# A change to a kernel

A Trainium2 kernel in Tile for eight cores. Each change is traced through the code before it is run; then its result is given, and at the end why.

## The inputs

From the reference program:

~~~python
kernel_name = 'mk_decoder_postln_d1_seqx_r2_754a04'
~~~

The reference program's inputs, by name, type and shape, before any split over the cores:

~~~text
x: bfloat16 [4, 2048, 512]
ctx_1024: bfloat16 [4, 154, 512]
fside_1x16xSxS2_0: bfloat16 [1, 16, 2048, 154]
L0_attn_Wq: bfloat16 [512, 512]
L0_attn_Wk: bfloat16 [512, 512]
L0_attn_fc1_w: bfloat16 [16, 1]
L0_attn_fc1_b: bfloat16 [16]
L0_attn_fc2_w: bfloat16 [512, 16]
L0_attn_fc2_b: bfloat16 [512]
L0_xattn_w_out: bfloat16 [512, 512]
L0_ffn_W_in: bfloat16 [512, 2048]
L0_ffn_b_in: bfloat16 [2048]
L0_ffn_W_out: bfloat16 [2048, 512]
L0_ffn_b_out: bfloat16 [512]
~~~

## The kernel

This version passes the check below. Lines that stand in the diff are not repeated here, as marked.

~~~python
import math
import ml_dtypes
import numpy as np
import concourse.bass as bass
from concourse import mybir
from concourse.libnrt import (
    PhysicalAddress,
    get_dma_mask_from_physical,
    logical_to_physical_core_id,
)
ENG = mybir.EngineType
BF = mybir.dt.bfloat16
F32 = mybir.dt.float32
I16 = mybir.dt.int16
ACTF = mybir.ActivationFunctionType
ALU = mybir.AluOpType
AX = mybir.AxisListType
PSUM = bass.MemoryType.PSUM
D = 512
NT = 8
NK = 154
HD = 32
GW = 4 * NK
VW = 4 * (HD + 1)
GP = 640
FF = 2048
WCOLS = 2056
QMAX = 32767.0
EPS = 1e-5
SQRT_FMAX = float(np.float32(1.8446742e19))
ALL = [list(range(8))]
def input_shard_spec():
    eight = ("core_a", "core_b", "hbm")
    return {
        "x": (("core_a", "core_b"), None, None),
        "ctx_1024": (("core_a", "core_b"), None, None),
        "L0_ffn_W_in": (None, eight),
        "L0_ffn_W_out": (eight, None),
    }
def _tables():
    bf = ml_dtypes.bfloat16
    inv = np.float32(32.0) ** (-np.arange(0, D, 2, dtype=np.float32) / np.float32(D))
    ang = np.arange(2048, dtype=np.float32)[:, None] * inv[None, :].astype(np.float32)
    trig = np.stack([np.cos(ang.astype(np.float64)), np.sin(ang.astype(np.float64))])
    trig = trig.reshape(2, 2, 4, 2, 128, 2, 128)
    trig = trig.transpose(3, 6, 1, 0, 5, 2, 4).reshape(2, 128, 2, 2, 2, 512)
    low = np.arange(128)[None, :] <= np.arange(128)[:, None]
    causal = np.where(low, 0.0, -1e30)
    other = np.zeros((2, 128, 128), np.float32)
    other[0] = -1e30
    vinit = np.zeros((128, 4, 5, VW), np.float32)
    for pos in range(GW):
        vinit[pos % 128, :, pos // 128, (pos // NK) * 33 + 32] = 1.0
    consts = np.stack([np.eye(128), causal], axis=1)
    return trig.astype(bf), consts.astype(bf), other.astype(bf), vinit.astype(bf)
def _rank_address(arm, r):
    phys = logical_to_physical_core_id(
        arm.logical - arm.logical % 8 + r, arm.node_id_4, trn_type="TRN2"
    )
    return PhysicalAddress.from_phys(phys, node_id=arm.node_id_4)
def _send(cc, arm, r, dst, src, sem):
    to = _rank_address(arm, r)
    mask = get_dma_mask_from_physical(arm.pa.phys, to.phys)
    cc.remote_dma(
        dst, src, remote_sem=sem, pid=to.pnc, routing_id=to.rid, dma_engine_mask=mask
    )
    return bin(mask).count("1")
def _arrivals(arm, r, ranks):
    to = _rank_address(arm, r).phys
    return sum(
        bin(get_dma_mask_from_physical(_rank_address(arm, k).phys, to)).count("1") for k in ranks
    )
def kernel(tc, ins, outs):
    nc = tc.nc
    x_in = ins["x"]
    ctx_in = ins["ctx_1024"]
    fs = ins["fside_1x16xSxS2_0"]
    out = outs[0]
    trig_np, consts_np, other_np, vinit_np = _tables()
    trig_d = nc.inline_tensor(trig_np, name="trig_tab")
    consts_d = nc.inline_tensor(consts_np, name="consts_tab")
    other_d = nc.inline_tensor(other_np, name="other_tab")
    vinit_d = nc.inline_tensor(vinit_np, name="vinit_tab")
    eye32_d = nc.inline_tensor(np.eye(128, dtype=np.float32), name="eye32_tab")
    pid = nc.sync.partition_id()
    h = nc.sync.snap(pid % 2)
    const = tc.alloc_tile_pool(name="const", bufs=1)
    small = tc.alloc_tile_pool(name="small", bufs=6)
    consts = const.tile([128, 2, 128], BF, name="consts")
    ident, causal = consts[:, 0], consts[:, 1]
    other = const.tile([128, 128], BF, name="other")
    ident32 = const.tile([128, 128], F32, name="ident32")
    f1b = const.tile([128, 48], F32, name="f1b")
    f1bf = const.tile([128, 48], BF, name="f1bf")
    b1 = const.tile([48, 1], F32, name="b1")
    b1bf = const.tile([48, 1], BF, name="b1bf")
    fc2T = const.tile([48, D], BF, name="fc2T")
    Kbd = const.tile([128, 4, GW], BF, name="Kbd")
    Vblk = const.tile([128, 4, 5, VW], BF, name="Vblk")
# ... lines 100 to 107 stand in the diff
    ones1 = const.tile([1, 128], BF, name="ones1")
    ones32 = const.tile([1, 128], F32, name="ones32")
    mhalf = const.tile([128, 1], F32, name="mhalf")
    oparts = const.tile([128, NT, 2], F32, name="oparts")
    ocol = const.tile([128, NT], F32, name="ocol")
    rsc = const.tile([128, 3, NT], F32, name="rsc")
    hT = const.tile([48, 1024], BF, name="hT")
# ... lines 115 to 153 stand in the diff
    nc.vector.memset(ones1[:], 1.0)
# ... lines 155 to 316 stand in the diff
        r = [rsc[:, j, i : i + 1] for j in range(3)]
        nc.vector.tensor_scalar(r[2], ocol[:, i : i + 1], 1.0, 1e37, ALU.max, ALU.min)
        nc.vector.reciprocal(r[0], r[2])
        nc.vector.tensor_scalar(r[2], r[0], SQRT_FMAX, None, ALU.mult)
# ... lines 321 to 327 stand in the diff
            t = i0 + j
# ... lines 329 to 342 stand in the diff
        nc.vector.scalar_tensor_tensor(
            v[:], pa[:], 1.0, x_own[:, t], ALU.mult, ALU.add, accum_out=st[:, 0:1]
        )
        sc, lim, eps = (rsc[:, j, t : t + 1] for j in range(3))
        nc.vector.tensor_scalar(st[:, 1:2], st[:, 0:1], -1.0 / D, None, ALU.mult)
        nc.vector.tensor_scalar(st[:, 3:4], st[:, 1:2], sc, None, ALU.mult)
# ... lines 349 to 383 stand in the diff
                lg[:, b, 0 : 2 * NK], ident,
                bt[:, 4 * g + 2 * b : 4 * g + 2 * b + 2, :].rearrange("p a k -> p (a k)"),
                start=True, stop=False,
            )
        for b in range(2):
            nc.tensor.matmul(
                lg[:, b, 0 : 2 * NK], x1T[:, t, g, :], Kbd[:, g, b * 2 * NK : (b + 1) * 2 * NK],
                start=False, stop=True,
            )
        nm = nms[u] = small.tile([128, 2, 2], BF, name="nm")
        nc.vector.tensor_reduce(
            nm[:], lg[:, :, 0 : 2 * NK].rearrange("p b (a k) -> p b a k", a=2), AX.X, ALU.max, negate=True
        )
    def unit_exp(u):
        lg, nm = lgs.pop(u), nms.pop(u)
        for b in range(2):
            nc.tensor.matmul(
                lg[:, b, 0 : 2 * NK].rearrange("p (a k) -> p a k", a=2), ident,
                nm[:, b, :].unsqueeze(2).broadcast_to([128, 2, NK]),
                start=False, stop=True, skip_group_check=True,
            )
        nc.scalar.activation(
            Pb[u % 3][:, 0:GW].rearrange("p (b k) -> p b k", b=2), lg[:, :, 0 : 2 * NK],
# ... lines 407 to 413 stand in the diff
        nc.scalar.copy(PT[:], pt[:, 0:5, :])
    def unit_pv(u):
        t, g = divmod(u, 4)
# ... lines 417 to 423 stand in the diff
        rc = small.tile([128, 4], F32, name="rc")
        nc.vector.reciprocal(rc[:], pv4[:, :, 32])
        nc.vector.tensor_tensor(
# ... lines 427 to 443 stand in the diff
        nc.vector.tensor_add(v[:], po[:], x1[:, t])
        bs = small.tile([128, 6], F32, name="bs")
        nc.vector.bn_stats(bs[:], v[:])
# ... lines 447 to 503 stand in the diff
        sc = const.tile([128, 1], F32, name="mx_sc" + tag)
# ... lines 505 to 595 stand in the diff
~~~

## The check

Each version is built for the chip and then run in the instruction-level simulator with its race detector on. The run must end, and the outputs must be finite and agree with the reference within bounds. A version can fail by a data race, a semaphore race, a deadlock, NaN or inf, wrong values, a read of memory that it has not written, or a refusal by the build. The simulator fills memory that was never written with NaN and refuses most reads of bytes that still belong to an earlier tile. Tile gives a tile its slot at its first write; tiles of one tag take their slots in the order in which the code first writes them, while other ready work may be reordered; a deadlock over slots is found when the kernel is built.

## Change 1, to the kernel above

~~~diff
--- before.py
+++ after.py
@@ -100,8 +100,6 @@
     wout = const.tile([128, 4, D], BF, name="wout")
     wg = const.tile([128, 8, WCOLS], BF, name="wg")
     x_own = const.tile([128, NT, D], BF, name="x_own")
-    x2 = const.tile([128, NT, D], BF, name="x2")
-    x2T = const.tile([128, 4, 1024], BF, name="x2T")
     binb = const.tile([128, 16], F32, name="binb")
     binbf = const.tile([128, 16], BF, name="binbf")
     boutr = const.tile([1, D], BF, name="boutr")
@@ -115,39 +113,48 @@
     amx = const.tile([128, NT], F32, name="amx")
     wam = const.tile([128, 4], F32, name="wam")
     wsc = const.tile([128, 4], F32, name="wsc")
+    wq_n = const.tile([128, 2, 4, D], BF, name="slot_a")
+    xT = const.tile([128, 4, 1024], BF, name="slot_b")
+    warm = const.tile([128, 512], BF, name="warm")
     xs1 = tc.alloc_tile_pool(name="xs1", bufs=1)
     x1 = xs1.tile([128, NT, D], BF, name="x1")
     x1T = xs1.tile([128, NT, 4, 128], BF, name="x1T")
+    s2 = tc.alloc_tile_pool(name="s2", bufs=2)
+    biasp = tc.alloc_tile_pool(name="biasp", bufs=3)
     s1 = tc.alloc_tile_pool(name="s1", bufs=1)
     s1w = tc.alloc_tile_pool(name="s1w", bufs=2)
     trig = s1.tile([128, 2, 2, 2, 512], BF, name="trig")
-    wq_n = s1.tile([128, 2, 4, D], BF, name="wq_n")
     wT = s1.tile([128, 2, 4, D], BF, name="wT")
-    xT = s1.tile([128, 4, 1024], BF, name="xT")
     kT = s1.tile([128, 2, 4, 512], BF, name="kT")
     kTo = s1.tile([128, 2, 4, 512], BF, name="kTo")
     qT = s1.tile([128, 4, 1024], BF, name="qT")
     ctxn = s1.tile([128, 2, D], BF, name="ctxn")
     fc2n = s1.tile([128, 4, 16], BF, name="fc2n")
-    wqp = tc.alloc_tile_pool(name="wqp", bufs=1)
-    winn = wqp.tile([128, 4, 256], BF, name="winn")
-    woutn = wqp.tile([128, 2, D], BF, name="woutn")
-    wsend = wqp.tile([128, WCOLS], BF, name="wsend")
+    winn = s1.tile([128, 4, 256], BF, name="winn")
+    woutn = s1.tile([128, 2, D], BF, name="woutn")
+    wsend = s1.tile([128, WCOLS], BF, name="wsend")
+    wirow = s1.tile([128, 2, D], BF, name="wirow")
+    wi16 = s1.tile([128, 4, D], I16, name="wi16")
+    wiq = s1.tile([128, 2, D], BF, name="wiq")
+    ps = tc.alloc_tile_pool(name="ps", bufs=2, space=PSUM)
+    fsv = fs[0].rearrange("a (i h p) k -> h i p a k", h=2, p=128)
+    bias_t = {}
+    def load_bias(t):
+        bt = biasp.tile([128, 16, NK], BF, name="bias")
+        nc.sync.dma_start(bt[:], fsv[bass.ds(h, 1), t].squeeze(0))
+        bias_t[t] = bt
     xv = x_in[0].rearrange("(i h p) d -> h p i d", h=2, p=128)
+    trig_v = trig_d[:, :, :, :, :, :]
+    nc.scalar.dma_start(wq_n[:, 0], ins["L0_attn_Wk"][:, :].rearrange("(m p) d -> p m d", p=128))
     nc.sync.dma_start(consts[:], consts_d[:, :, :])
     nc.sync.dma_start(x_own[:, 0:4], xv[bass.ds(h, 1), :, 0:4].squeeze(0))
-    nc.sync.dma_start(wq_n[:, 0], ins["L0_attn_Wk"][:, :].rearrange("(m p) d -> p m d", p=128))
-    nc.sync.dma_start(trig[:, 0], trig_d[:, :, :, :, :, :][bass.ds(h, 1), :, 0].squeeze(0))
+    nc.sync.dma_start(trig[:, 0], trig_v[bass.ds(h, 1), :, 0].squeeze(0))
     nc.sync.dma_start(x_own[:, 4:8], xv[bass.ds(h, 1), :, 4:8].squeeze(0))
-    nc.sync.dma_start(trig[:, 1], trig_d[:, :, :, :, :, :][bass.ds(h, 1), :, 1].squeeze(0))
     nc.sync.dma_start(wq_n[:, 1], ins["L0_attn_Wq"][:, :].rearrange("(m p) d -> p m d", p=128))
+    nc.sync.dma_start(trig[:, 1], trig_v[bass.ds(h, 1), :, 1].squeeze(0))
     nc.sync.dma_start(other[:], other_d[:, :, :][bass.ds(h, 1)].squeeze(0))
-    nc.sync.dma_start(ident32[:], eye32_d[:, :])
-    nc.sync.dma_start(winn[:], ins["L0_ffn_W_in"][:, :].rearrange("(k p) f -> p k f", p=128))
-    nc.sync.dma_start(woutn[:], ins["L0_ffn_W_out"][:, :].rearrange("(k p) f -> p k f", p=128))
-    nc.sync.dma_start(Vblk[:], vinit_d[:, :, :, :])
-    nc.sync.dma_start(wout[:], ins["L0_xattn_w_out"][:, :].rearrange("(k p) f -> p k f", p=128))
-    nc.vector.memset(ctxn[:], 0.0)
+    nc.vector.memset(warm[:], 0.0)
+    nc.vector.memset(ctxn[:, 1], 0.0)
     nc.vector.memset(f1bf[:], 0.0)
     nc.vector.memset(b1bf[:], 1.0)
     nc.vector.memset(fc2T[:], 0.0)
@@ -155,162 +162,129 @@
     nc.vector.memset(ones32[:], 1.0)
     nc.vector.memset(mhalf[:], -0.5)
     nc.vector.memset(Kbd[:], 0.0)
-    nc.gpsimd.dma_start(ctxn[:, 0], ctx_in[0, 0:128, :])
-    nc.gpsimd.dma_start(ctxn[0 : NK - 128, 1], ctx_in[0, 128:NK, :])
-    nc.gpsimd.dma_start(fc2n[:], ins["L0_attn_fc2_w"][:, :].rearrange("(m p) j -> p m j", p=128))
+    Pb = [s2.tile([128, GP], BF, name="P%d" % k, bufs=1) for k in range(3)]
+    for p in Pb:
+        nc.vector.memset(p[:, GW:GP], 0.0)
+    nc.sync.dma_start(ctxn[:, 0], ctx_in[0, 0:128, :])
+    nc.sync.dma_start(ctxn[0 : NK - 128, 1], ctx_in[0, 128:NK, :])
+    nc.sync.dma_start(fc2n[:], ins["L0_attn_fc2_w"][:, :].rearrange("(m p) j -> p m j", p=128))
     f1row = ins["L0_attn_fc1_w"][:, :].rearrange("j o -> o j")
-    nc.gpsimd.dma_start(f1bf[:, 0:16], f1row.broadcast_to([128, 16]))
-    nc.gpsimd.dma_start(f1bf[:, 32:48], f1row.broadcast_to([128, 16]))
+    nc.sync.dma_start(f1bf[:, 0:16], f1row.broadcast_to([128, 16]))
+    nc.sync.dma_start(f1bf[:, 32:48], f1row.broadcast_to([128, 16]))
     b1col = ins["L0_attn_fc1_b"][:].unsqueeze(1)
-    nc.gpsimd.dma_start(b1bf[0:16], b1col)
-    nc.gpsimd.dma_start(b1bf[32:48], b1col)
-    nc.gpsimd.dma_start(binbf[:], ins["L0_ffn_b_in"][:].rearrange("(f p) -> p f", p=128))
-    nc.gpsimd.dma_start(boutr[:], ins["L0_ffn_b_out"][:].unsqueeze(0))
-    for hh in range(4):
-        lo = hh * NK
-        while lo < (hh + 1) * NK:
-            hi = min((hh + 1) * NK, (lo // 128 + 1) * 128)
-            c, p0, n = lo // 128, lo % 128, hi - lo
-            src = ctx_in[0, lo - hh * NK : hi - hh * NK, :].rearrange("k (g a d) -> k g a d", g=4, a=4)
-            nc.gpsimd.dma_start(
-                Vblk[p0 : p0 + n, :, c, hh * 33 : hh * 33 + 32], src[:, :, hh, :]
-            )
-            lo = hi
-    ps1 = tc.alloc_tile_pool(name="ps1", bufs=2, space=PSUM)
+    nc.sync.dma_start(b1bf[0:16], b1col)
+    nc.sync.dma_start(b1bf[32:48], b1col)
+    nc.sync.dma_start(fc2T[16:17, :], ins["L0_attn_fc2_b"][:].unsqueeze(0))
+    nc.sync.dma_start(ident32[:], eye32_d[:, :])
+    nc.sync.dma_start(Vblk[:], vinit_d[:, :, :, :])
+    load_bias(0)
+    nc.sync.dma_start(wout[:], ins["L0_xattn_w_out"][:, :].rearrange("(k p) f -> p k f", p=128))
+    load_bias(1)
+    nc.sync.dma_start(winn[:], ins["L0_ffn_W_in"][:, :].rearrange("(k p) f -> p k f", p=128))
+    nc.sync.dma_start(woutn[:], ins["L0_ffn_W_out"][:, :].rearrange("(k p) f -> p k f", p=128))
+    load_bias(2)
+    nc.sync.dma_start(binbf[:], ins["L0_ffn_b_in"][:].rearrange("(f p) -> p f", p=128))
+    nc.sync.dma_start(boutr[:], ins["L0_ffn_b_out"][:].unsqueeze(0))
+    def load_values():
+        for hh in range(4):
+            lo = hh * NK
+            while lo < (hh + 1) * NK:
+                hi = min((hh + 1) * NK, (lo // 128 + 1) * 128)
+                c, p0, n = lo // 128, lo % 128, hi - lo
+                src = ctx_in[0, lo - hh * NK : hi - hh * NK, :].rearrange("k (g a d) -> k g a d", g=4, a=4)
+                nc.gpsimd.dma_start(
+                    Vblk[p0 : p0 + n, :, c, hh * 33 : hh * 33 + 32], src[:, :, hh, :]
+                )
+                lo = hi
+    def big(name="lg"):
+        return ps.tile([128, 2, 512], F32, name=name, bufs=3)
+    def evac(dst, src, eng):
+        if eng == 0:
+            nc.vector.tensor_copy(dst, src)
+        else:
+            nc.scalar.copy(dst, src)
     def transpose_to(dst, srcs, eng):
         n = len(srcs)
-        pt = ps1.tile([128, 8, 128], BF, name="ptr")
+        pt = ps.tile([128, 8, 128], BF, name="pm")
         for j, s in enumerate(srcs):
             nc.tensor.transpose(pt[:, j, :], s, ident)
-        if eng == 0:
-            nc.vector.tensor_copy(dst, pt[:, 0:n, :])
-        else:
-            nc.scalar.copy(dst, pt[:, 0:n, :])
-    def weight_T(w):
+        evac(dst, pt[:, 0:n, :], eng)
+    def warm_up(n):
+        pw = big()
+        for j in range(n):
+            nc.tensor.matmul(pw[:, j % 2], warm[:, 0:128], warm[:], start=True, stop=True)
+    def weight_T(w, engs):
         for kt in range(0, 4, 2):
             transpose_to(
                 wT[:, w, kt : kt + 2, :].rearrange("p a (m c) -> p (a m) c", m=4),
                 [wq_n[:, w, m, (kt + a) * 128 : (kt + a + 1) * 128] for a in range(2) for m in range(4)],
-                kt // 2,
+                engs[kt // 2],
             )
-    def x_T(n):
+    def x_T(n, engs):
         for kt in range(0, 4, 2):
             transpose_to(
                 xT[:, kt : kt + 2, n * 512 : (n + 1) * 512].rearrange("p a (i c) -> p a i c", i=4),
                 [x_own[:, n * 4 + i, (kt + a) * 128 : (kt + a + 1) * 128] for a in range(2) for i in range(4)],
-                kt // 2,
+                engs[kt // 2],
             )
     def project(w, n, dst):
         cs = slice(n * 512, (n + 1) * 512)
         for mp in range(2):
             raw = s1w.tile([128, 2, 512], BF, name="raw")
+            pp = big()
             for half in range(2):
                 m = mp + 2 * half
-                pp = ps1.tile([128, 512], F32, name="pp")
                 for kt in range(4):
                     nc.tensor.matmul(
-                        pp[:], wT[:, w, kt, m * 128 : (m + 1) * 128], xT[:, kt, cs],
+                        pp[:, half], wT[:, w, kt, m * 128 : (m + 1) * 128], xT[:, kt, cs],
                         start=kt == 0, stop=kt == 3,
                     )
-                nc.scalar.copy(raw[:, half], pp[:])
-            co, si = trig[:, n, 0, mp], trig[:, n, 1, mp]
-            ta = s1w.tile([128, 512], BF, name="ta")
-            tb = s1w.tile([128, 512], BF, name="tb")
-            nc.vector.tensor_mul(ta[:], raw[:, 0], co)
-            nc.vector.tensor_mul(tb[:], raw[:, 1], si)
-            nc.vector.tensor_sub(dst[:, mp], ta[:], tb[:])
-            ta = s1w.tile([128, 512], BF, name="ta")
-            tb = s1w.tile([128, 512], BF, name="tb")
-            nc.vector.tensor_mul(ta[:], raw[:, 1], co)
-            nc.vector.tensor_mul(tb[:], raw[:, 0], si)
-            nc.vector.tensor_add(dst[:, mp + 2], ta[:], tb[:])
-    with tc.collective(replica_groups=ALL, shared_outs=[kTo[:], wg[:]], sems=3) as cc:
-        x_T(0)
-        weight_T(0)
-        for n in range(2):
-            if n == 1:
-                x_T(1)
-            project(0, n, kT[:, n])
-            for arm in tc.SwitchCoreId([ENG.Pool], n=256):
-                _send(cc, arm, (arm.logical % 8) ^ 1, kTo[:, n], kT[:, n], cc.sems[n])
-        for n in range(2):
-            cc.wait_inc(cc.sems[n], 16, acquire=[kTo[:, n]])
-        weight_T(1)
-        for n in range(2):
-            project(1, n, qT[:, :, n * 512 : (n + 1) * 512])
+            nc.scalar.copy(raw[:], pp[:])
+            co, si = (trig[:, n, j, mp].unsqueeze(1).broadcast_to([128, 2, 512]) for j in range(2))
+            ta = s1w.tile([128, 2, 512], BF, name="ta")
+            tb = s1w.tile([128, 2, 512], BF, name="tb")
+            nc.vector.tensor_mul(ta[:], raw[:], co)
+            nc.vector.tensor_mul(tb[:], raw[:], si)
+            nc.vector.tensor_sub(dst[:, mp], ta[:, 0], tb[:, 1])
+            nc.vector.tensor_add(dst[:, mp + 2], ta[:, 1], tb[:, 0])
+    def prepare_fc():
         nc.vector.tensor_copy(f1b[:], f1bf[:])
         nc.vector.tensor_copy(b1[:], b1bf[:])
         nc.vector.tensor_copy(binb[:], binbf[:])
-        wirow = wqp.tile([128, 2, D], BF, name="wirow")
-        for f in range(2):
-            transpose_to(wirow[:, f, :].rearrange("p (k c) -> p k c", k=4),
-                         [winn[:, kt, f * 128 : (f + 1) * 128] for kt in range(4)], 0)
-        for f in range(2):
-            nc.vector.tensor_reduce(wam[:, f : f + 1], wirow[:, f], AX.X, ALU.max, apply_absolute_value=True)
-            nc.vector.tensor_reduce(wam[:, 2 + f : 3 + f], woutn[:, f], AX.X, ALU.max, apply_absolute_value=True)
-        nc.vector.tensor_scalar(wam[:], wam[:], 1e-8, None, ALU.max)
-        nc.vector.reciprocal(wsc[:], wam[:])
-        nc.vector.tensor_scalar(wsc[:], wsc[:], 127.0, None, ALU.mult)
-        wi16 = wqp.tile([128, 4, D], I16, name="wi16")
-        wiq = wqp.tile([128, 2, D], BF, name="wiq")
-        for f in range(2):
-            nc.vector.tensor_scalar(wi16[:, f], wirow[:, f], wsc[:, f : f + 1], 127.0, ALU.mult, ALU.min)
-            nc.vector.tensor_scalar(wi16[:, 2 + f], woutn[:, f], wsc[:, 2 + f : 3 + f], 127.0, ALU.mult, ALU.min)
-        nc.vector.tensor_copy(wiq[:], wi16[:, 0:2])
-        nc.vector.tensor_copy(wsend[:, 1024:2048].rearrange("p (f d) -> p f d", f=2), wi16[:, 2:4])
-        for kt in range(4):
-            transpose_to(
-                wsend[:, kt * 256 : (kt + 1) * 256].rearrange("p (f c) -> p f c", f=2),
-                [wiq[:, f, kt * 128 : (kt + 1) * 128] for f in range(2)], 0,
-            )
-        nc.vector.tensor_scalar(
-            wsend[:, 2048:2056].bitcast(F32), wam[:], 1.0 / 127.0, None, ALU.mult
-        )
-        inc = cc.remote_dma_broadcast_einops(wg[:], wsend[:], remote_sem=cc.sems[2], repeat="R p f -> S p R f")
-        cc.wait_inc(cc.sems[2], inc, acquire=[wg[:]])
-    wqp.release()
-    biasp = tc.alloc_tile_pool(name="biasp", bufs=3)
-    fsv = fs[0].rearrange("a (i h p) k -> h i p a k", h=2, p=128)
-    bias_t = {}
-    def load_bias(t):
-        bt = biasp.tile([128, 16, NK], BF, name="bias")
-        nc.sync.dma_start(bt[:], fsv[bass.ds(h, 1), t].squeeze(0))
-        bias_t[t] = bt
-    for base in (0, 32):
-        pt = ps1.tile([128, 8, 128], BF, name="ptr")
+        pt = ps.tile([128, 8, 128], BF, name="pm")
         for m in range(4):
             nc.tensor.transpose(pt[0:16, m, :], fc2n[:, m, :], ident)
-        nc.vector.tensor_copy(fc2T[base : base + 16, :].rearrange("p (m c) -> p m c", m=4), pt[0:16, 0:4, :])
-    nc.sync.dma_start(fc2T[16:17, :], ins["L0_attn_fc2_b"][:].unsqueeze(0))
-    for c in range(2):
-        n = 128 if c == 0 else NK - 128
-        pt = ps1.tile([128, 8, 128], BF, name="ptr")
-        for g in range(4):
-            nc.tensor.transpose(pt[:, g, :], ctxn[:, c, g * 128 : (g + 1) * 128], ident)
-        for a in range(4):
-            nc.vector.tensor_copy(
-                Kbd[32 * a : 32 * a + 32, :, a * NK + c * 128 : a * NK + c * 128 + n],
-                pt[32 * a : 32 * a + 32, 0:4, 0:n],
-            )
-    for t in range(3):
-        load_bias(t)
+        for base in (0, 32):
+            nc.scalar.copy(fc2T[base : base + 16, :].rearrange("p (m c) -> p m c", m=4), pt[0:16, 0:4, :])
+    def prepare_keys():
+        for c in range(2):
+            n = 128 if c == 0 else NK - 128
+            pt = ps.tile([128, 8, 128], BF, name="pm")
+            for g in range(4):
+                nc.tensor.transpose(pt[:, g, :], ctxn[:, c, g * 128 : (g + 1) * 128], ident)
+            for a in range(4):
+                nc.vector.tensor_copy(
+                    Kbd[32 * a : 32 * a + 32, :, a * NK + c * 128 : a * NK + c * 128 + n],
+                    pt[32 * a : 32 * a + 32, 0:4, 0:n],
+                )
     isq = 1.0 / math.sqrt(D)
     def scores(i, whose):
         w = (i + 1) * 128
         keys, mask = ((kT, causal), (kTo, other[:]))[whose]
-        ps = ps1.tile([128, 1024], F32, name="sc")
+        pst = big()
         for n in range((w + 511) // 512):
             c0, c1 = n * 512, min(w, n * 512 + 512)
             for m in range(4):
                 nc.tensor.matmul(
-                    ps[:, c0:c1], qT[:, m, i * 128 : (i + 1) * 128], keys[:, n, m, 0 : c1 - c0],
+                    pst[:, n, 0 : c1 - c0], qT[:, m, i * 128 : (i + 1) * 128], keys[:, n, m, 0 : c1 - c0],
                     start=m == 0, stop=m == 3,
                 )
                 if m == 0 and c1 == w:
-                    nc.tensor.matmul(ps[:, i * 128 : w], ident, mask, start=False, stop=False)
+                    nc.tensor.matmul(pst[:, n, i * 128 - c0 : w - c0], ident, mask, start=False, stop=False)
         junk = s1w.tile([128, 1024], BF, name="junk")
         nc.scalar.activation(
-            junk[:, 0:w], ps[:, 0:w], ACTF.Exp, scale=isq, accum_out=oparts[:, i, whose : whose + 1]
+            junk[:, 0:w], pst[:].rearrange("p a b -> p (a b)")[:, 0:w], ACTF.Exp, scale=isq,
+            accum_out=oparts[:, i, whose : whose + 1],
         )
     def row_scalars(i):
         nc.vector.tensor_add(ocol[:, i : i + 1], oparts[:, i, 0:1], oparts[:, i, 1:2])
@@ -321,7 +295,7 @@
         nc.vector.tensor_mul(r[1], r[2], r[2])
         nc.vector.tensor_scalar(r[2], r[0], r[0], EPS, ALU.mult, ALU.mult)
     def hidden16(i0, k):
-        ph = ps1.tile([128, 512], F32, name="pp")
+        ph = ps.tile([128, 512], F32, name="pm")
         w = k * 128
         for j in range(k):
             dg = s1w.tile([128, 128], F32, name="dg")
@@ -329,14 +303,14 @@
             nc.vector.tensor_scalar(dg[:], ident32[:], ocol[:, t : t + 1], None, ALU.mult)
             nc.tensor.matmul(ph[0:48, j * 128 : (j + 1) * 128], f1b[:], dg[:], start=True, stop=True)
         cs = slice(i0 * 128, i0 * 128 + w)
-        hF = s1w.tile([48, 512], F32, name="hF")
-        hH = s1w.tile([48, 512], BF, name="hH")
+        hF = s1w.tile([48, 256], F32, name="hF")
+        hH = s1w.tile([48, 256], BF, name="hH")
         nc.scalar.activation(hT[0:32, cs], ph[0:32, 0:w], ACTF.Relu, bias=b1[0:32])
         nc.scalar.activation(hF[32:48, 0:w], ph[32:48, 0:w], ACTF.Relu, bias=b1[32:48])
         nc.vector.tensor_copy(hH[32:48, 0:w], hF[32:48, 0:w])
         nc.vector.tensor_sub(hT[32:48, cs], hF[32:48, 0:w], hH[32:48, 0:w])
     def norm1(t):
-        pa = ps1.tile([128, D], F32, name="pp")
+        pa = ps.tile([128, D], F32, name="pm")
         nc.tensor.matmul(pa[:], hT[:, t * 128 : (t + 1) * 128], fc2T[:], start=True, stop=True)
         v = s1w.tile([128, D], F32, name="v")
         st = small.tile([128, 4], F32, name="st")
@@ -349,35 +323,48 @@
         sq = s1w.tile([128, D], BF, name="sq")
         nc.scalar.activation(sq[:], v[:], ACTF.Square, bias=st[:, 3:4], scale=sc, accum_out=st[:, 2:3])
         rs = small.tile([128, 4], F32, name="rs1")
-        nc.vector.tensor_scalar(rs[:, 0:1], st[:, 2:3], 1.0 / D, None, ALU.mult)
-        nc.vector.tensor_add(rs[:, 0:1], rs[:, 0:1], eps)
+        nc.gpsimd.tensor_scalar(rs[:, 0:1], st[:, 2:3], 1.0 / D, eps, ALU.mult, ALU.add)
         nc.gpsimd.tensor_tensor(rs[:, 1:2], rs[:, 0:1], mhalf[:], ALU.pow)
         nc.vector.tensor_scalar(rs[:, 2:3], st[:, 2:3], lim, sc, ALU.is_le, ALU.mult)
-        nc.vector.tensor_mul(rs[:, 3:4], rs[:, 1:2], rs[:, 2:3])
+        return v, st, rs
+    def norm1_end(t, parts):
+        v, st, rs = parts
+        nc.vector.tensor_scalar(rs[:, 3:4], rs[:, 1:2], rs[:, 2:3], None, ALU.mult)
         nc.vector.tensor_scalar(x1[:, t], v[:], st[:, 1:2], rs[:, 3:4], ALU.add, ALU.mult)
-        transpose_to(x1T[:, t], [x1[:, t, k * 128 : (k + 1) * 128] for k in range(4)], 0)
-    for i in range(NT):
-        scores(i, 0)
-    for i in range(NT):
-        scores(i, 1)
-        row_scalars(i)
-        if i % 2:
-            hidden16(i - 1, 2)
-        if i >= 2:
-            norm1(i - 2)
-    norm1(6)
-    norm1(7)
-    ps1.release()
-    s2 = tc.alloc_tile_pool(name="s2", bufs=2)
-    Pb = [s2.tile([128, GP], BF, name="P%d" % k, bufs=1) for k in range(3)]
-    for p in Pb:
-        nc.vector.memset(p[:, GW:GP], 0.0)
-    ps2 = tc.alloc_tile_pool(name="ps2", bufs=2, space=PSUM)
+        transpose_to(x1T[:, t], [x1[:, t, k * 128 : (k + 1) * 128] for k in range(4)], 1)
+    def quant_w(step, cc):
+        if step == 0:
+            transpose_to(wirow[:].rearrange("p f (k c) -> p (f k) c", k=4),
+                         [winn[:, kt, f * 128 : (f + 1) * 128] for f in range(2) for kt in range(4)], 1)
+        elif step == 1:
+            nc.vector.tensor_reduce(wam[:, 0:2], wirow[:], AX.X, ALU.max, apply_absolute_value=True)
+        elif step == 2:
+            nc.vector.tensor_reduce(wam[:, 2:4], woutn[:], AX.X, ALU.max, apply_absolute_value=True)
+            nc.vector.tensor_scalar(wam[:], wam[:], 1e-8, None, ALU.max)
+            nc.vector.reciprocal(wsc[:], wam[:])
+            nc.vector.tensor_scalar(wsc[:], wsc[:], 127.0, None, ALU.mult)
+        elif step == 3:
+            for f in range(2):
+                nc.vector.tensor_scalar(wi16[:, f], wirow[:, f], wsc[:, f : f + 1], 127.0, ALU.mult, ALU.min)
+            nc.scalar.copy(wiq[:], wi16[:, 0:2])
+        elif step == 4:
+            for f in range(2):
+                nc.vector.tensor_scalar(
+                    wi16[:, 2 + f], woutn[:, f], wsc[:, 2 + f : 3 + f], 127.0, ALU.mult, ALU.min
+                )
+            nc.vector.tensor_scalar(wsend[:, 2048:2056].bitcast(F32), wam[:], 1.0 / 127.0, None, ALU.mult)
+            transpose_to(wsend[:, 0:1024].rearrange("p (k c) -> p k c", k=8),
+                         [wiq[:, f, kt * 128 : (kt + 1) * 128] for kt in range(4) for f in range(2)], 1)
+        elif step == 5:
+            nc.vector.tensor_copy(wsend[:, 1024:2048].rearrange("p (f d) -> p f d", f=2), wi16[:, 2:4])
+            return cc.remote_dma_broadcast_einops(
+                wg[:], wsend[:], remote_sem=cc.sems[2], repeat="R p f -> S p R f"
+            )
+    lgs, nms, pts, atts, aTs = {}, {}, {}, {}, {}
     NU = 4 * NT
-    lgs, nms, pts, atts, vs = {}, {}, {}, {}, {}
     def unit_logits(u):
         t, g = divmod(u, 4)
-        lg = lgs[u] = ps2.tile([128, 2, 512], F32, name="lg", bufs=3)
+        lg = lgs[u] = big()
         bt = bias_t[t]
         for b in range(2):
             nc.tensor.matmul(
@@ -407,7 +394,7 @@
             ACTF.Exp, scale=1.0 / math.sqrt(HD),
         )
     def unit_T(u):
-        pt = ps2.tile([128, 8, 128], BF, name="pm")
+        pt = ps.tile([128, 8, 128], BF, name="pm")
         for c in range(5):
             nc.tensor.transpose(pt[:, c, :], Pb[u % 3][:, c * 128 : (c + 1) * 128], ident)
         PT = pts[u] = s2.tile([128, 5, 128], BF, name="PT")
@@ -417,7 +404,7 @@
         PT = pts.pop(u)
         if g == 0:
             atts[t] = s2.tile([128, D], BF, name="att")
-        pv = ps2.tile([128, D], F32, name="pm")
+        pv = ps.tile([128, D], F32, name="pm")
         for c in range(5):
             nc.tensor.matmul(pv[:, 0:VW], PT[:, c, :], Vblk[:, g, c, :], start=c == 0, stop=c == 4)
         pv4 = pv[:, 0:VW].rearrange("p (a e) -> p a e", a=4)
@@ -427,17 +414,16 @@
             atts[t][:, g * 128 : (g + 1) * 128].rearrange("p (a e) -> p a e", a=4),
             pv4[:, :, 0:32], rc[:].unsqueeze(2).broadcast_to([128, 4, 32]), ALU.mult,
         )
-    aTs = {}
     def tile_attT(t):
         att = atts.pop(t)
-        pt = ps2.tile([128, 8, 128], BF, name="pm")
-        for k in range(4):
-            nc.tensor.transpose(pt[:, k, :], att[:, k * 128 : (k + 1) * 128], ident)
         aT = aTs[t] = s2.tile([128, 4, 128], BF, name="aT")
-        nc.vector.tensor_copy(aT[:], pt[:, 0:4, :])
-    def tile_out(t):
+        transpose_to(aT[:], [att[:, k * 128 : (k + 1) * 128] for k in range(4)], 1)
+    def rstd(rs, var):
+        nc.gpsimd.tensor_scalar(rs[:, 0:1], var, EPS, None, ALU.add)
+        nc.gpsimd.tensor_tensor(rs[:, 1:2], rs[:, 0:1], mhalf[:], ALU.pow)
+    def tile_out(t, x2, last):
         aT = aTs.pop(t)
-        po = ps2.tile([128, D], F32, name="pm")
+        po = ps.tile([128, D], F32, name="pm")
         for k in range(4):
             nc.tensor.matmul(po[:], aT[:, k, :], wout[:, k, :], start=k == 0, stop=k == 3)
         v = s2.tile([128, D], F32, name="v")
@@ -447,57 +433,103 @@
         mv = small.tile([128, 2], F32, name="mv")
         nc.vector.bn_aggr(mv[:], bs[:])
         rs = small.tile([128, 2], F32, name="rs")
-        nc.gpsimd.tensor_scalar(rs[:, 0:1], mv[:, 1:2], 1.0, EPS, ALU.mult, ALU.add)
-        nc.gpsimd.tensor_tensor(rs[:, 1:2], rs[:, 0:1], mhalf[:], ALU.pow)
-        nc.gpsimd.tensor_scalar(x2[:, t], v[:], mv[:, 0:1], rs[:, 1:2], ALU.subtract, ALU.mult)
-    def tile_x2T(t):
-        nc.vector.tensor_reduce(amx[:, t : t + 1], x2[:, t], AX.X, ALU.max, apply_absolute_value=True)
-        pt = ps2.tile([128, 8, 128], BF, name="pm")
-        for k in range(4):
-            nc.tensor.transpose(pt[:, k, :], x2[:, t, k * 128 : (k + 1) * 128], ident)
-        nc.vector.tensor_copy(x2T[:, :, t * 128 : (t + 1) * 128], pt[:, 0:4, :])
-    with tc.manual_schedule(engines={ENG.PE}):
-        for s in range(NU + 12):
+        rstd(rs, mv[:, 1:2])
+        if not last:
+            nc.gpsimd.tensor_scalar(x2[:, t], v[:], mv[:, 0:1], rs[:, 1:2], ALU.subtract, ALU.mult)
+            return
+        nc.vector.tensor_scalar(v[:], v[:], mv[:, 0:1], None, ALU.subtract)
+        big_v = small.tile([128, 1], F32, name="big_v")
+        nc.vector.tensor_reduce(big_v[:], v[:], AX.X, ALU.max, apply_absolute_value=True)
+        nc.vector.tensor_scalar(amx[:, t : t + 1], big_v[:], rs[:, 1:2], None, ALU.mult)
+        return v, rs
+    def tile_x2T(t, x2, x2T):
+        transpose_to(x2T[:, :, t * 128 : (t + 1) * 128],
+                     [x2[:, t, k * 128 : (k + 1) * 128] for k in range(4)], 1)
+    order = tc.manual_schedule(engines={ENG.PE, ENG.DVE, ENG.Activation, ENG.Pool})
+    order.__enter__()
+    with tc.collective(replica_groups=ALL, shared_outs=[kTo[:], wg[:]], sems=3) as cc:
+        warm_up(8)
+        weight_T(0, (0, 1))
+        x_T(0, (0, 1))
+        for n in range(2):
+            project(0, n, kT[:, n])
+            for arm in tc.SwitchCoreId([ENG.Pool], n=256):
+                _send(cc, arm, (arm.logical % 8) ^ 1, kTo[:, n], kT[:, n], cc.sems[n])
+            if n == 0:
+                x_T(1, (1, 1))
+        load_values()
+        for n in range(2):
+            cc.wait_inc(cc.sems[n], 16, acquire=[kTo[:, n]])
+        weight_T(1, (1, 1))
+        for n in range(2):
+            project(1, n, qT[:, :, n * 512 : (n + 1) * 512])
+        prepare_fc()
+        n1 = {}
+        for i in range(NT):
+            scores(i, 0)
+            scores(i, 1)
+            if i >= 1:
+                row_scalars(i - 1)
+            if i == 0:
+                prepare_keys()
+            if i >= 2 and i % 2 == 0:
+                hidden16(i - 2, 2)
+            if i >= 4:
+                norm1_end(i - 4, n1.pop(i - 4))
+            if i >= 3:
+                n1[i - 3] = norm1(i - 3)
+        row_scalars(7)
+        x2 = const.tile([128, NT, D], BF, name="slot_a")
+        x2T = const.tile([128, 4, 1024], BF, name="slot_b")
+        extra = {}
+        def at(s, f, *a):
+            extra.setdefault(s, []).append((f, a))
+        at(0, hidden16, 6, 2)
+        for s, t in ((1, 5), (3, 6), (5, 7)):
+            at(s, lambda t: n1.__setitem__(t, norm1(t)), t)
+        for s, t in ((0, 4), (2, 5), (4, 6), (6, 7)):
+            at(s, lambda t: norm1_end(t, n1.pop(t)), t)
+        sent = []
+        for k in range(6):
+            at(9 + 2 * k, lambda k: sent.append(quant_w(k, cc)), k)
+        late = []
+        for t in range(NT):
+            at(4 * t + 7, tile_attT, t)
+            at(4 * t + 8, lambda t: late.append(tile_out(t, x2, t == NT - 1)), t)
+            if t < NT - 1:
+                at(4 * t + 12, lambda t: nc.vector.tensor_reduce(
+                    amx[:, t : t + 1], x2[:, t], AX.X, ALU.max, apply_absolute_value=True), t)
+                at(4 * t + 12, tile_x2T, t, x2, x2T)
+        for s in range(NU + 5):
+            if 0 <= s - 2 < NU:
+                unit_T(s - 2)
             if s < NU:
-                if s % 4 == 0 and s // 4 + 2 < NT and s >= 4:
+                if s % 4 == 0 and s >= 4 and s // 4 + 2 < NT:
                     load_bias(s // 4 + 2)
                 unit_logits(s)
             if 0 <= s - 1 < NU:
                 unit_exp(s - 1)
-            if 0 <= s - 2 < NU:
-                unit_T(s - 2)
             if 0 <= s - 3 < NU:
                 unit_pv(s - 3)
-            if s >= 7 and (s - 7) % 4 == 0 and (s - 7) // 4 < NT:
-                tile_attT((s - 7) // 4)
-            if s >= 8 and (s - 8) % 4 == 0 and (s - 8) // 4 < NT:
-                tile_out((s - 8) // 4)
-            if s >= 11 and (s - 11) % 4 == 0 and (s - 11) // 4 < NT:
-                tile_x2T((s - 11) // 4)
-    ps2.release()
-    s2.release()
-    biasp.release()
-    s1w.release()
-    s1.release()
-    xs1.release()
-    ffn = tc.alloc_tile_pool(name="ffn", bufs=1)
-    fw = tc.alloc_tile_pool(name="fw", bufs=3)
-    ps3 = tc.alloc_tile_pool(name="ps3", bufs=3, space=PSUM)
-    def global_amax(cols, tag):
+            for f, a in extra.get(s, ()):
+                f(*a)
+        cc.wait_inc(cc.sems[2], sent[-1], acquire=[wg[:]])
+    def global_amax(cols, tag, between):
         mine = const.tile([128, 1], F32, name="mx_mine" + tag)
         every = const.tile([128, 8], F32, name="mx_all" + tag)
         nc.vector.tensor_reduce(mine[:], cols, AX.X, ALU.max, apply_absolute_value=True)
         with tc.collective(replica_groups=ALL, shared_outs=[every[:]], sems=1) as cc:
             (recv,) = cc.sems
             inc = cc.remote_dma_broadcast_einops(every[:], mine[:], remote_sem=recv, repeat="R p f -> S p (R f)")
+            between()
             cc.wait_inc(recv, inc, acquire=[every[:]])
         red = const.tile([128, 1], F32, name="mx_red" + tag)
         nc.vector.tensor_reduce(red[:], every[:], AX.X, ALU.max)
-        pr = ps3.tile([128, 512], F32, name="pf")
+        pr = ps.tile([128, 512], F32, name="pm")
         nc.tensor.transpose(pr[0:1, 0:128], red[:], ident32[:])
         one = const.tile([1, 1], F32, name="mx_one" + tag)
         nc.vector.tensor_reduce(one[:], pr[0:1, 0:128], AX.X, ALU.max)
-        pr2 = ps3.tile([128, 512], F32, name="pf")
+        pr2 = ps.tile([128, 512], F32, name="pm")
         nc.tensor.matmul(pr2[:, 0:1], ones32[:], one[:], start=True, stop=True)
         am = const.tile([128, 1], F32, name="mx_am" + tag)
         nc.vector.tensor_scalar(am[:], pr2[:, 0:1], 1e-8, None, ALU.max)
@@ -505,91 +537,126 @@
         nc.vector.reciprocal(sc[:], am[:])
         nc.vector.tensor_scalar(sc[:], sc[:], QMAX, None, ALU.mult)
         return am, sc
-    am1, sc1 = global_amax(amx[:], "a")
+    def last_x2():
+        v, rs = late[-1]
+        nc.vector.tensor_scalar(x2[:, NT - 1], v[:], rs[:, 1:2], None, ALU.mult)
+        tile_x2T(NT - 1, x2, x2T)
+        warm_up(8)
+    am1, sc1 = global_amax(amx[:], "a", last_x2)
+    s1w.release()
+    s1.release()
+    biasp.release()
+    s2.release()
+    xs1.release()
+    ffn = tc.alloc_tile_pool(name="ffn", bufs=1)
+    fw = tc.alloc_tile_pool(name="fw", bufs=3)
     xi = ffn.tile([128, 4, 1024], I16, name="xi")
     xq = ffn.tile([128, 4, 1024], BF, name="xq")
+    wsc_all = wg[:, :, 2048:2056].bitcast(F32)
+    gsc = ffn.tile([128, 8, 2], F32, name="gsc")
     for n in range(2):
         cs = slice(n * 512, (n + 1) * 512)
-        nc.vector.tensor_scalar(xi[:, :, cs], x2T[:, :, cs], sc1[:], QMAX, ALU.mult, ALU.min)
-        nc.vector.tensor_copy(xq[:, :, cs], xi[:, :, cs])
-    wsc_all = wg[:, :, 2048:2056].bitcast(F32)
-    gsc = ffn.tile([128, 8, 2], F32, name="gsc")
-    nc.vector.tensor_scalar(gsc[:], wsc_all[:, :, 0:2], am1[:], 1.0 / QMAX, ALU.mult, ALU.mult)
+        for kt, eng in ((0, 0), (2, 1), (1, 0), (3, 1)):
+            nc.vector.tensor_scalar(xi[:, kt, cs], x2T[:, kt, cs], sc1[:], QMAX, ALU.mult, ALU.min)
+            evac(xq[:, kt, cs], xi[:, kt, cs], eng)
+        if n == 0:
+            nc.vector.tensor_scalar(gsc[:], wsc_all[:, :, 0:2], am1[:], 1.0 / QMAX, ALU.mult, ALU.mult)
     hid = ffn.tile([128, 2, 16, 512], BF, name="hid")
     hacc = ffn.tile([128, 2, 16], F32, name="hacc")
     for n in range(2):
         cs = slice(n * 512, (n + 1) * 512)
-        for f in range(16):
-            pf = ps3.tile([128, 512], F32, name="pf")
-            for kt in range(4):
-                c0 = kt * 256 + (f % 2) * 128
-                nc.tensor.matmul(
-                    pf[:], wg[:, f // 2, c0 : c0 + 128], xq[:, kt, cs], start=kt == 0, stop=kt == 3
+        for fp in range(8):
+            pf = big()
+            for fo in range(2):
+                f = 2 * fp + fo
+                for j, kt in enumerate((0, 1, 2, 3)):
+                    c0 = kt * 256 + fo * 128
+                    nc.tensor.matmul(
+                        pf[:, fo], wg[:, fp, c0 : c0 + 128], xq[:, kt, cs], start=j == 0, stop=j == 3
+                    )
+                nc.scalar.activation(
+                    hid[:, n, f], pf[:, fo], ACTF.Gelu, bias=binb[:, f : f + 1], scale=gsc[:, fp, fo : fo + 1]
                 )
-            nc.scalar.activation(
-                hid[:, n, f], pf[:], ACTF.Gelu, bias=binb[:, f : f + 1], scale=gsc[:, f // 2, f % 2 : f % 2 + 1]
-            )
-            nc.vector.tensor_reduce(
-                hacc[:, n, f : f + 1], hid[:, n, f], AX.X, ALU.max, apply_absolute_value=True
-            )
-    am2, sc2 = global_amax(hacc[:].rearrange("p a b -> p (a b)"), "b")
+                nc.vector.tensor_reduce(
+                    hacc[:, n, f : f + 1], hid[:, n, f], AX.X, ALU.max, apply_absolute_value=True
+                )
+    pys = {}
+    def ffn2_start(t):
+        if t % 2 == 0:
+            pys[t // 2] = big()
+        nc.tensor.matmul(pys[t // 2][:, t % 2], ones1[:], boutr[:], start=True, stop=False)
+    def ffn2_step(t, f):
+        c0 = 1024 + (f % 2) * 512
+        nc.tensor.matmul(
+            pys[t // 2][:, t % 2], hid[:, t // 4, f, (t % 4) * 128 : (t % 4 + 1) * 128],
+            wg[:, f // 2, c0 : c0 + 512], start=False, stop=f == 15,
+        )
+    def gap2():
+        warm_up(6)
+        ffn2_start(0)
+        ffn2_start(1)
+    am2, sc2 = global_amax(hacc[:].rearrange("p a b -> p (a b)"), "b", gap2)
     osc = ffn.tile([128, 8, 2], F32, name="osc")
     nc.vector.tensor_scalar(osc[:], wsc_all[:, :, 2:4], am2[:], 1.0 / QMAX, ALU.mult, ALU.mult)
     yall = ffn.tile([128, NT, 8, D], BF, name="yall")
     ov = out[:, :, :].rearrange("b (i h p) d -> i p b h d", h=2, p=128)
-    def quantize(n):
-        for f in range(16):
+    def quantize(n, fs):
+        for f in fs:
             hi = fw.tile([128, 512], I16, name="hi")
             nc.vector.tensor_scalar(hi[:], hid[:, n, f], sc2[:], QMAX, ALU.mult, ALU.min)
-            nc.vector.tensor_scalar(
-                hid[:, n, f], hi[:], osc[:, f // 2, f % 2 : f % 2 + 1], None, ALU.mult
-            )
-    def ffn2_start(t):
-        py = ps3.tile([128, D], F32, name="py", bufs=5)
-        nc.tensor.matmul(py[:], ones1[:], boutr[:], start=True, stop=False)
-        return py
-    def ffn2_step(py, t, f):
-        c0 = 1024 + (f % 2) * 512
-        nc.tensor.matmul(
-            py[:], hid[:, t // 4, f, (t % 4) * 128 : (t % 4 + 1) * 128], wg[:, f // 2, c0 : c0 + 512],
-            start=False, stop=f == 15,
-        )
-    def finish(cc, py, t):
+            o = osc[:, f // 2, f % 2 : f % 2 + 1]
+            if f % 2:
+                nc.scalar.activation(hid[:, n, f], hi[:], ACTF.Copy, scale=o)
+            else:
+                nc.vector.tensor_scalar(hid[:, n, f], hi[:], o, None, ALU.mult)
+    def norm3(t):
         v = fw.tile([128, D], F32, name="v3")
-        nc.vector.tensor_add(v[:], py[:], x2[:, t])
+        nc.vector.tensor_add(v[:], pys[t // 2][:, t % 2], x2[:, t])
         bs = small.tile([128, 6], F32, name="bs")
         nc.vector.bn_stats(bs[:], v[:])
         mv = small.tile([128, 2], F32, name="mv")
         nc.vector.bn_aggr(mv[:], bs[:])
         rs = small.tile([128, 2], F32, name="rs")
-        nc.gpsimd.tensor_scalar(rs[:, 0:1], mv[:, 1:2], 1.0, EPS, ALU.mult, ALU.add)
-        nc.gpsimd.tensor_tensor(rs[:, 1:2], rs[:, 0:1], mhalf[:], ALU.pow)
+        rstd(rs, mv[:, 1:2])
         y = fw.tile([128, D], BF, name="y")
         nc.vector.tensor_scalar(y[:], v[:], mv[:, 0:1], rs[:, 1:2], ALU.subtract, ALU.mult)
+        return y
+    def ship(cc, t, y):
         for arm in tc.SwitchCoreId([ENG.Pool, ENG.SP], n=256):
             r = arm.logical % 8
             if r:
                 _send(cc, arm, 0, yall[:, t, r], y[:], cc.sems[t])
             else:
                 nc.sync.dma_start(ov[t, :, 0, 0], y[:])
+    def collect(cc, t):
+        for arm in tc.SwitchCoreId([ENG.Pool, ENG.SP], n=256):
+            if arm.logical % 8 == 0:
                 cc.wait_inc(cc.sems[t], _arrivals(arm, 0, range(1, 8)), acquire=[yall[:, t]])
                 nc.sync.dma_start(ov[t, :, 0, 1], yall[:, t, 1])
                 for b in range(1, 4):
                     nc.sync.dma_start(ov[t, :, b], yall[:, t, 2 * b : 2 * b + 2])
     with tc.collective(replica_groups=ALL, shared_outs=[yall[:]], sems=NT) as cc:
         cc.wait_entry_barrier(synchronizes=[yall[:]])
-        quantize(0)
-        pys = [ffn2_start(t) for t in range(4)]
+        quantize(0, range(16))
         for f in range(16):
-            for t in range(4):
-                ffn2_step(pys[t], t, f)
-        quantize(1)
-        for t in range(4):
-            finish(cc, pys[t], t)
-        for t in range(4, 8):
-            py = ffn2_start(t)
+            for t in range(2):
+                ffn2_step(t, f)
+        quantize(1, range(8))
+        for t in range(2, NT):
+            ffn2_start(t)
             for f in range(16):
-                ffn2_step(py, t, f)
-            finish(cc, py, t)
-    for p in (ps3, fw, ffn, small, const):
+                ffn2_step(t, f)
+            if t == 2:
+                y0 = norm3(0)
+                y1 = norm3(1)
+                ship(cc, 0, y0)
+                ship(cc, 1, y1)
+                collect(cc, 0)
+                quantize(1, range(8, 16))
+                collect(cc, 1)
+            y = norm3(t)
+            ship(cc, t, y)
+            collect(cc, t)
+    order.__exit__(None, None, None)
+    for p in (ps, fw, ffn, small, const):
         p.release()
~~~

### Trace

1. Hunks in order.
 - Constants: `x2` and `x2T` go. `wq_n` and `xT` enter `const` as "slot_a" and "slot_b", and `warm` is new.
 - Pools: `s2` and `biasp` open before `s1`, the `wqp` tiles move to `s1`, and one PSUM pool `ps` replaces three.
 - Loads move mostly to `nc.sync`; the `Vblk` values go to `load_values`.
 - Attention is split into `norm1`/`norm1_end`, `quant_w` steps and an `extra` table, under a manual order for PE, DVE, Activation and Pool.
 - Last tile: `amx` comes from fp32 and `x2[:, 7]` is written in `last_x2`.
 - FFN uses `big()` and `pys`; sending splits into `ship` and `collect`.

2. PSUM. "pm" holds [128,8,128] BF or [128,512] F32, 2048 bytes each, times 2 bufs: 2 banks. "lg" is 4096 bytes times 3: 6 banks. The sum is 8, exactly the 8 banks of a partition that the Trainium skill states.

3. Can "lg" slots lock in program order? At trip s `unit_logits(s)` opens one while u=s-1 awaits `unit_exp(s-1)`, so two are live. In the FFN, `pys[0]` opens in `gap2`, `pys[1]` at t=2, `pys[2]` at t=4 and `pys[3]` at t=6. The fourth needs slot 0, and `norm3(0)` and `norm3(1)` stand in trip t=2. Every release precedes its need.

4. "pm" in one unit trip: `unit_T` is drained by `nc.scalar.copy(PT[:]...)`, `unit_pv` by DVE, and each extra drains its own tile before the next. No holder spans two later allocations.

5. Accumulation. `pst[:, n]` gives each n its own bank, and at i=4 the mask goes to columns 0:128 of n=1 after m=0 started them. `pys[0][:, 0]` and `[:, 1]` are two banks, and `warm_up` uses another slot. A `first_mm` clears only its own bank, so the bias opened in `gap2` survives.

6. Order of the first stage. i=2: `row_scalars(1)`, then `hidden16(0, 2)`. i=3: `norm1(0)`. i=4: `norm1_end(0)`, then `norm1(1)`. i=7: `norm1_end(3)`, `norm1(4)`. Then `row_scalars(7)`; at s=0 `hidden16(6, 2)` and `norm1_end(4)`; tiles 5, 6, 7 end at s=2, 4, 6. Logits of tile 4 start at s=16. With k=2 the widths reach 256, so `hF` at 256 columns fits. `x1` is written before every reader.

7. Unit loop. `Pb[u%3]` is written at s=u+1 and transposed at s=u+2. Columns GW:GP are cleared by the memset. att t opens at s=4t+3 and is read at 4t+7, two live. The last: `tile_attT(7)` at 35, `tile_out(7)` at 36, and `range(NU + 5)` ends at 36. `tile_x2T(6)` also lands at 36, after its x2 at 32. `bias` 3 is loaded at s=4, after the last read of bias 0 at s=3.

8. Reuse of "slot_a": 2*4*512 against 8*512 elements, both 8192 bytes. `wq_n` is last read in `weight_T(1, (1, 1))`; x2 is first written at s=8. "slot_b": `xT` is last read by `project(1, 1, ...)`, and x2T is first written at s=12. One buffer each, ordered on release.

9. Unwritten bytes? `ctxn[:, 0]` is fully loaded, so only half 1 needs its memset. `fc2T` is cleared, row 16 is loaded, and rows 0:16 and 32:48 are copied in `prepare_fc`. `warm` has its memset. `wsend` gets 0:1024 and 2048:2056 in step 4 and 1024:2048 in step 5 before the broadcast. Index kt*2+f gives columns kt*256+f*128, matching the FFN's `c0`.

10. Collectives. Pool sends both halves, issues the value loads, then waits for 16 on each semaphore; the peer's sends depend on nothing received. `sent[-1]` is step 5's count, appended at s=19. For yall, ranks 1 to 7 send without waiting on rank 0's collection. y has 3 slots: y0, y1, y2, and t=3 follows ship 0. Semaphore t serves only tile t.

11. Legality. Pool's new `tensor_scalar` reads `st`, `mv` and `rsc`, all SBUF, so the PSUM ban is not touched. `hid` odd columns use ACT Copy with a [128,1] scale. I16 to BF copies run on ACT from SBUF.

12. `amx[:, 7]` comes from fp32 while x2 is bf16. Rounding can put |x2| up to about 0.2 percent above the amax. `ALU.min` caps the positive side; a negative one could reach about -32830 in int16. This needs the global maximum to lie in a last tile and a negative value of a last tile to round outward past it. The Trainium skill does not say how that conversion ends. A remote risk.

13. SBUF, bytes per partition, at the peak.
 - `const`: 62186 up to wsc, plus slots 16384, warm 1024, mx 104 = 79698.
 - `small`: 100*6 = 600. `xs1`: 16384.
 - `s2`: 3840+2560+2048+2048+4096 = 14592. `biasp`: 14784.
 - `s1`: five of 8192, plus 2048+128+2048+2048+4112+2048+4096+2048 = 59536.
 - `s1w`: 12288+4096+1024+2048+1024+4096+2048 = 26624.
 - Sum: 212218. The skill gives 224 less 16 KiB, about 208 KiB. About 600 remain.

14. Does padding to 32 bytes break that? Small const tiles and wsend add 414. If each of the 48 `small` slots is padded, 936 more, giving 213568, over by 576 against a full 208 KiB. If each tag's whole run is padded, 72 more, giving 212704, which fits. The printed lines do not settle the granularity, so this remains the main doubt.

15. Later stage: `ffn` is 8192+8192+64+32768+128+64+65536 = 114944, and `fw` 12288. With const and small that is 207530, and the earlier pools are released first. `wait_entry_barrier(synchronizes=[yall[:]])` guards the reused bytes.

16. Weighing: no race, stale read or slot cycle follows. The riskiest new access is x2 on the bytes of `wq_n`, closed by `weight_T(1, (1, 1))` standing before every `tile_out`. A build refusal for space is the rival, resting on unseen rounding; the unpadded sum fits. The forecast is a pass, with reserve for space.

Verdict before the run: it passes the check (chance of passing: 68 in 100).

### Result

The version was refused by the build.

~~~text
ValueError: Not enough space for pool "s1w" with 26 kb per partition, max_allocated=0 in MemoryType.SB. There was 25.28125 kb per partition left
Pool allocated at kernel.py:148
~~~

## Trying a fix

Step 14 already raised this fault: padding beyond step 13's total. "s1w" asks 26 kb, 26624 bytes; the 25.28125 kb left is 25888, a shortfall of 736. A repair must free that; `junk` has two 2048-byte buffers, written only by Activation and never read.

~~~diff
--- before.py
+++ after.py
@@ -282,5 +282,5 @@
                 if m == 0 and c1 == w:
                     nc.tensor.matmul(pst[:, n, i * 128 - c0 : w - c0], ident, mask, start=False, stop=False)
-        junk = s1w.tile([128, 1024], BF, name="junk")
+        junk = s1w.tile([128, 1024], BF, name="junk", bufs=1)
         nc.scalar.activation(
             junk[:, 0:w], pst[:].rearrange("p a b -> p (a b)")[:, 0:w], ACTF.Exp, scale=isq,
~~~

One buffer for `junk` brings "s1w" to 24576 bytes, leaving 1312 of the 25888. Successive `junk` tiles are written by Activation alone in a fixed order, so the single slot can form no cycle and no value depends on it. The later `ffn` stage has room after the releases. What remains is that the space refusal hid everything after it: the manual order, the reused slots and the collectives have not yet run. Chance of passing: 77 in 100.

The patched version passed the check.

The run confirms that the smaller `junk` cures the refusal for the check: the build, the simulation and the comparison all passed, though the patched version was not run on a chip. It gives up only the second `junk` buffer. `sq`, also written by Activation and never read, would have freed 1024 bytes with `bufs=1`; no run tested that. The exact padding remains unmeasured.

## Why change 1 failed

All SBUF pools open together must fit one partition, each slot rounded up to 32 bytes. The fit rule comes from the message, the usable size from the Trainium skill's table. Before the change, `wqp.release()` came before `biasp` opened, and `s2` opened later still, so `s1w` never shared a partition with all three. The rounding adds 1350 bytes to step 13's total. The 25888 bytes left in the message imply about as much.

On a chip. The build refuses this version, so no program exists and nothing reaches a chip.

The trace in hindsight. Step 14 found the deciding sum but left it as one case of two, and step 16 built on the wrong one. Step 14 reached "giving 213568, over by 576" and then said "The printed lines do not settle the granularity". Step 16 then rested on "the unpadded sum fits".

Padding applies to each tile, and `bufs` gives each tag that many slots. In `alloc_tile_pool(name="small", bufs=6)` eight tags of at most 24 bytes therefore take 48 slots of 32 bytes, 1536 rather than 600. The alternative of padding a tag's whole run was assumed without support.

Step 13's raw total recounts correctly, but its roughly 600 spare bytes were fewer than the 936 that `small` alone gains. That comparison decided the case before the run.

Step 10 is also wrong where it says that Pool "then waits for 16 on each semaphore". By default `cc.wait_inc` only declares the expected count and holds no engine; this core's later accesses to the buffers in `acquire=`, here `kTo[:, n]`, wait for it. The slip has no part in the refusal.

The int16 doubt of step 12 stands in the patched version too, because the patch does not touch those lines.

To carry over. When a change makes pools coexist that were released in turn before, add every live pool with each slot rounded up to 32 bytes per partition. Where the raw sum leaves little space, count the padding of every small tile, times `bufs`, and compare it with the spare bytes before calling it a fit.
